# A change to a kernel

A Trainium2 kernel in raw Bass for eight cores. Each change is traced through the code before it is run; then its result is given, and at the end why.

## The inputs

From the reference program:

~~~python
kernel_name = 'mk_conv_preact_d4_conv_nchw128_921e75'
~~~

The reference program's inputs, by name, type and shape, before any split over the cores:

~~~text
x: float32 [4, 128, 128, 128]
L0_conv_ln_w: float32 [128]
L0_conv_ln_b: float32 [128]
L0_conv_W_in: float32 [512, 128]
L0_conv_conv_w: float32 [256, 4]
L0_conv_conv_b: float32 [256]
L0_conv_W_xproj: float32 [40, 256]
L0_conv_W_dt: float32 [256, 8]
L0_conv_b_dt: float32 [256]
L0_conv_A_log: float32 [256, 16]
L0_conv_D: float32 [256]
L0_conv_W_out: float32 [128, 256]
L1_conv_w_kg: float32 [36, 32, 3, 3]
L1_conv_b_kg: float32 [36]
L1_conv_w_pw: float32 [128, 32, 1, 1]
L1_conv_b_pw: float32 [128]
L2_conv_weight: float32 [8, 128, 128, 3, 3]
L2_conv_bias_e: float32 [8, 128]
L2_conv_fc_w: float32 [8, 128]
L2_conv_fc_b: float32 [8]
L2_conv_se_w1: float32 [16, 128]
L2_conv_se_w2: float32 [128, 16]
L3_conv_weight: float32 [128, 128, 3, 3]
L3_conv_conv_bias: float32 [128]
L3_conv_bias: float32 [1]
~~~

## The kernel

This version passes the check below. Parts that the changes do not touch are left out, as marked.

~~~python
from contextlib import ExitStack
import numpy as np
import concourse.bass as bass
from concourse import mybir
from concourse.bass import ds
F32 = mybir.dt.float32
F32R = mybir.dt.float32r
ALU = mybir.AluOpType
ACT = mybir.ActivationFunctionType
CORES = 8
BATCH, C, H, W = 4, 128, 128, 128
ROWS = 4
T = ROWS * W
# ... lines 14 to 16 left out
HALVES = 2
DS = 16
D_CONV = 4
QUADS = 4
STATES = 4
GROUPS = DS // STATES
UNITS = HALVES * GROUPS
NUNITS = UNITS * TILES
X_BUFS, DA_BANKS, ZS_BUFS, U_BUFS = 5, 3, 3, 2
# ... lines 26 to 28 left out
PAIRS = W // 2
# ... lines 30 to 41 left out
AT = {
    "norm_in": -12, "variance": -11, "xn": -10, "xc1": -10, "xc0": -9, "silu": -8,
    "xdbl": -7, "dt": -6, "delta": -5, "du": -4, "rep0": -4, "rep1": -2,
# ... lines 45 to 47 left out
FIRST, LAST = min(AT.values()), NUNITS - UNITS + max(AT.values())
def steps():
    return range(FIRST, LAST + 1)
def tile_at(w, stage):
    t, left = divmod(w - AT[stage], UNITS)
# ... lines 53 to 55 left out
def on_pool(q):
    return q % UNITS in (1, 3, 5)
POOLED = [sum(on_pool(j) for j in range(n)) for n in range(NUNITS + 1)]
# ... lines 59 to 62 left out
def held(q):
    return q % UNITS == UNITS - 1
def due(q):
    return q + 2 if on_pool(q) or held(q) else q + 1
def shape_tables():
# ... lines 68 to 72 left out
    for n in range(DS):
        state_sel[C_ROW + STATES * (n % STATES) + n // STATES, n] = 1.0
    sum_sel = np.kron(np.eye(C // QUADS), np.ones((STATES, 1)))
# ... lines 76 to 112 left out
def build(nc, io, out):
    ctx = ExitStack()
    with ctx:
        def sb(name, shape, dt=F32):
            return ctx.enter_context(nc.sbuf_tensor(name, shape, dt))
        def sem(name):
            return ctx.enter_context(nc.semaphore(name))
# ... lines 120 to 122 left out
        c_sel = sb("c_sel", [C, GROUPS, C])
        sum_sel = sb("sum_sel", [C, C // QUADS])
        hl = [sb(f"hl{p}", [C, T], F32R) for p in range(2)]
        w_c = sb("w_c", [C, D_CONV, HALVES * C])
# ... lines 127 to 131 left out
        a_neg = sb("a_neg", [C, UNITS * QUADS])
        state = sb("state", [C, UNITS * QUADS])
        cols = sb("cols", [C, 64])
        (ln_w, ln_b, eps_gn, b_kg, b_pw, b_e, b_l3, b_one) = (cols[:, k:k + 1] for k in range(8))
# ... lines 136 to 141 left out
        w_sum, u_bias = (cols[:, lo:lo + 8].rearrange("p (k h) -> p k h", h=HALVES) for lo in (40, 48))
# ... lines 143 to 156 left out
        def quads(n):
            return take(QUADS * n).rearrange("p (d t) -> p d t", d=QUADS)
        chain = [quads(T) for _ in range(X_BUFS)]
        delta_rep, du_rep = ([quads(T) for _ in range(HALVES)] for _ in range(2))
        b_sb = [take(T) for _ in range(GROUPS)]
        c_sb = {g: take(T) for g in (1, 3)}
        u, zs = [halves() for _ in range(U_BUFS)], [halves() for _ in range(ZS_BUFS)]
        delta, tmp = halves(), halves()
        du = tmp
        xn = take(T + D_CONV)[:, 0:T + D_CONV - 1]
        g_tile = xn[:, D_CONV - 1:]
# ... lines 168 to 170 left out
        conv_rows = arena0[:, 4 * C:4 * C + D_CONV * HALVES * C].rearrange("p (k c) -> p k c", k=D_CONV)
# ... lines 172 to 210 left out
        by_column = [v[:, 0:ROWS * PADW].rearrange("p (r w) -> p r w", r=ROWS) for v in v_parts]
        shift_rounded = v_parts[0][:, ROWS * PADW:ROWS * PADW + 3 * C].rearrange("p (k m) -> p k m", k=3)
        with nc.sbuf_tensor("over", [C, RING * TAPS * T], F32) as over:
            prods = [over[:, TAPS * T * p:TAPS * T * (p + 1)].rearrange("p (k t) -> p k t", k=TAPS) for p in range(2)]
            row_t, g_norm = ([over[:, T * (k + lo):T * (k + lo + 1)] for k in range(SPECTRUM_RING)]
                             for lo in (0, SPECTRUM_RING))
            dft_w = over[:, TAPS * T:TAPS * T + TILES * C].rearrange("p (t c) -> p t c", t=TILES)
            x_tap = prods[1]
        v_parts += [sb(f"v_part{2 + k}", [C, SIZE], F32R)[:, :] for k in range(2)]
        v_hl = [[transformed(v_parts[2 * p + k]) for k in range(2)] for p in range(2)]
        v_win = [transformed(v) for v in (sb("v_win", [C, SIZE])[:, :], dft_flat[:, 18 * C:18 * C + SIZE])]
        assert 3 * SIZE <= TAPS * T
        bank = [ctx.enter_context(nc.psum_tensor(f"bank{k}", [C, T], F32)) for k in range(8)]
        work0, work1 = bank[0], bank[1]
        da_ps, c_ps, mid_ps, y_ps = bank[0:DA_BANKS], bank[3], bank[4:6], bank[6:8]
        o_ps = bank[1:4] + bank[6:7]
        low_ps = bank[2:4]
        conv_ps = {2: ((bank[2], bank[3]), (bank[4], bank[5])), 3: ((bank[4], bank[5]), (bank[7], bank[0]))}
        names = """weights_in kernels_in late_in prep_pool prep_dve prep_pe prep_act
# ... lines 230 to 236 stand in the diff
            avg_ready se1_ps se1_ready se2_ps seexp_ready seadd_ready se_ready
            w_rounded w_split w_halved w_mixed win2 v_ready2 v_high2 v_low2 conv2_ready mid_ready2 mixed2 conv2_done x2_upd
            g3_upper g3_lower rowt_ps rowt_ready dftw_ps dftw_ready dftt_ready spec_ps
            xt_ready rot1_done o_ps o_ready ta_ready low_ps low_ready
            own_rows win3 v_ready3 v_high3 v_low3 conv3_ready mid_ready3 mixed3 conv3_done out_ready pads_done""".split()
        S = {n: sem(n) for n in names}
# ... lines 243 to 248 stand in the diff
        def tiles(tile, count=TILES):
            for i in range(count):
                tile(i, i % 2, min(i, 2), min(count - 1 - i, 2))
        loads = [
            (square[:, :], io["t_square"]), (w_in_raw, io["w_in"]), (conv_rows, io["conv_rows"].partition_broadcast(C)),
            (w_x[:, :, :], io["w_x"]), (w_dt[:, :, :], io["w_dt"]), (w_out[:, :, :], io["w_out"]),
            (a_neg[:, :], io["a_log"]), (conv_w, io["conv_w"]), (ln_w, io["ln_w"]), (ln_b, io["ln_b"]),
            (conv_b, io["conv_b"]), (dt_b, io["b_dt"]), (d_skip, io["d"]),
            (b_kg[0:36, :], io["b_kg"]), (b_kg[64:100, :], io["b_kg"]), (b_pw, io["b_pw"]),
            (b_e, io["b_e"]), (b_l3, io["b_l3"]), (b_one, io["b_one"].partition_broadcast(C)),
            (state_sel_raw, io["t_state_sel"]), (sum_sel[:, :], io["t_sum_sel"]),
        ]
        loaded = 16 * len(loads)
        late = [
            (w2, io["w2"]), (w3, io["w3"]), (se_w1, io["se_w1"]), (se_w2, io["se_w2"]),
            (tab_a, io["t_ta"]), (tab_b, io["t_tb"]), (fw, io["t_fw"]), (fh, io["t_fh"]),
            (rot, io["t_rot"].partition_broadcast(C)), (lower_half, io["lower_half"].partition_broadcast(C)),
        ]
        LATE = 16 * len(late)
# ... lines 268 to 273 stand in the diff
            sp.sem_inc(S["x1_upd"], RING)
            sp.sem_inc(S["prod1_ready"], BC_BANKS)
            for k in range(8):
                if k == 4:
                    sp.wait_ge(S["weights_in"], loaded)
                sp.dma_start(xres[:, W + 2048 * k:W + 2048 * (k + 1)],
                             io["x"][:, 2048 * k:2048 * (k + 1)]).then_inc(x_first[k], 16)
            def replicate(t, h, src, dst, signal):
# ... lines 282 to 287 stand in the diff
                    sp.dma_start(dst[s::STATES, :], part).then_inc(signal, 16)
            for w in steps():
                for g in range(GROUPS):
# ... lines 291 to 298 stand in the diff
                    if t is not None:
                        sp.wait_ge(S["dts_ready"], t + 1)
                        if t:
                            sp.wait_ge(S["pprod_ready"], pooled(UNITS * (t - 1) + GROUPS + g + 1))
# ... lines 303 to 316 stand in the diff
                sp.dma_start(dst, src).then_inc(S["kernels_in"], 16)
            sp.wait_ge(S["x0_upd"], TILES)
            for dst, src in late:
                sp.dma_start(dst, src).then_inc(S["late_in"], 16)
            for i in range(TILES):
                sp.wait_ge(S["dftw_ready"], i + 1)
                sp.dma_start(dft_wt[ROWS * i:ROWS * (i + 1), :, :], dft_w[:, i, :]).then_inc(S["dftt_ready"], 16)
            def store(i, p, seen, left):
                sp.wait_ge(S["out_ready"], i + 1)
                sp.dma_start(out[:, T * i:T * (i + 1)], out_buf[p]).then_inc(stored[p], 16)
            tiles(store, OWN)
            for p in range(2):
                sp.wait_ge(stored[p], 16 * (OWN // 2))
        @block.tensor
        def _(pe):
            def mm(dst, lhs, rhs, start=True, stop=True):
                return pe.matmul(dst, lhs, rhs, start=start, stop=stop)
            pe.wait_ge(S["weights_in"], loaded)
            for k in range(4):
                last_mm = mm(bank[2][:, k:k + 1], w_in_raw[:, C * k:C * (k + 1)], ln_b)
            last_mm.then_inc(S["prep_pe"], 1)
            def group_norm(layer):
                s = layer + 1
                pe.wait_ge(S["mv_ready"], s)
                mm(work0[:, 0:1], groupmat, mv[:, 0:1]).then_inc(S["gmean_ps"], 1)
# ... lines 342 to 348 stand in the diff
                pe.wait_ge(S["dts_ready"], t + 1)
                if vectored(q):
                    pe.wait_ge(S["prod_ready"], vectored(q))
                mm(c_ps[:, :], c_sel[:, k % GROUPS, :], dts[t % 2]).then_inc(S["cbc_ready"], 1)
            def skip(t, h):
                pe.wait_ge(S["u_ready"], HALVES * (t + 1))
                if t:
                    pe.wait_ge(S["gate_done"], HALVES * (t - 1) + h + 1)
                mm(y_ps[h][:, :], w_skip[:, h, :], u[t % U_BUFS][:, h, :], stop=False).then_inc(S["skip_done"], 1)
            def sums(q):
                h, n = divmod(q % UNITS, GROUPS)
                if on_pool(q):
                    pe.wait_ge(S["pprod_ready"], pooled(q + 1))
                else:
                    pe.wait_ge(S["prod_ready"], vectored(q + 1))
                for d in range(QUADS):
                    m = mm(y_ps[h][32 * d:32 * (d + 1), :], sum_sel[:, :], chain[q % X_BUFS][:, d, :],
                           start=False, stop=(n == GROUPS - 1))
                m.then_inc(S["sums_done"], 1)
            def convolved(t, h):
                pe.wait_ge(S["xn_ready"], t + 1)
                for k in range(D_CONV):
                    m = mm(mid_ps[h][:, :], w_c[:, k, C * h:C * (h + 1)], xn[:, k:k + T],
                           start=(k == 0), stop=(k == D_CONV - 1))
                m.then_inc(S["xc_ready"], 1)
            for w in steps():
                t = tile_at(w, "silu")
                if t is not None:
                    for n, h in enumerate((1, 0)):
# ... lines 378 to 384 stand in the diff
                        sums(q)
                for h in range(HALVES):
                    t = tile_at(w, f"skip{h}")
                    if t is not None:
                        skip(t, h)
                t = tile_at(w, "project")
                if t is not None:
                    pe.wait_ge(S["gate_done"], HALVES * (t + 1))
                    pe.wait_ge(S["delta_ready"], min(t + 3, TILES))
                    mm(mid_ps[1][:, :], ident, px(t), stop=False)
                    for h in range(HALVES):
                        m = mm(mid_ps[1][:, :], w_out[:, h, :], zs[t % ZS_BUFS][:, h, :], start=False, stop=(h == 1))
                    m.then_inc(S["proj_ready"], 1)
                t = tile_at(w, "norm_in")
                if t is not None:
                    pe.wait_ge(S["g_ready"], t + 1)
                    if t:
                        pe.wait_ge(S["delta_ready"], t)
                    mm(mid_ps[0][:, :], center, g_tile).then_inc(S["cen_ready"], 1)
                t = tile_at(w, "variance")
                if t is not None:
                    pe.wait_ge(S["sq_ready"], t + 1)
                    if t >= 3:
                        pe.wait_ge(S["x0_upd"], t - 2)
                    mm(mid_ps[1][:, :], meanmat, sq).then_inc(S["var_ready"], 1)
                for h in range(HALVES):
                    t = tile_at(w, f"xc{h}")
                    if t is not None:
                        convolved(t, h)
                t = tile_at(w, "xdbl")
                if t is not None:
                    pe.wait_ge(S["zs_ready"], HALVES * t + 1)
                    for h in range(HALVES):
                        m = mm(mid_ps[1][:, :], w_x[:, h, :], u[t % U_BUFS][:, h, :], start=(h == 0), stop=(h == 1))
                    m.then_inc(S["xdbl_ready"], 1)
                t = tile_at(w, "dt")
                if t is not None:
                    pe.wait_ge(S["zs_ready"], HALVES * (t + 1))
# ... lines 423 to 428 stand in the diff
                if ky == 0:
                    pe.wait_ge(S["win1"], t + 1)
                m = mm(bank[2][:, :].rearrange("p (r w) -> p r w", r=ROWS), w_kg[:, ky, :],
                       win[t % WINS1][:, ky:ky + ROWS, 1:W + 1], start=(ky == 0), stop=(ky == 2))
                if ky == 2:
                    m.then_inc(S["bycol_ps"], 1)
            def join_columns(t, part):
                pe.wait_ge(S["byhigh_ready" if part == 0 else "bylow_ready"], t + 1)
                for kx in range(3):
                    m = mm(bank[3][:, :].rearrange("p (r w) -> p r w", r=ROWS), shift_rounded[:, kx, :],
                           by_column[part][:, :, kx:kx + W], start=(part == 0 and kx == 0), stop=(part == 1 and kx == 2))
                if part == 1:
                    m.then_inc(S["kern_ready"], 1)
            def pointwise(t, p):
                pe.wait_ge(S["x1_upd"], t + 1)
                mm(bank[p][:, :], w_pw[:, :], prods[p][:, TAPS - 1, :], stop=False)
                pe.wait_ge(S["sump_ready"], t + 1)
                mm(bank[p][:, :], w_pw[:, :], prods[p][:, 0, :], start=False).then_inc(S["pw_ready"], 1)
# ... lines 447 to 456 left out
            for part in range(2):
                join_columns(0, part)
# ... lines 459 to 483 left out
            def conv(t, p, layer, stop=True):
# ... lines 485 to 487 left out
                for c in range(len(PRODUCTS)):
                    dst = conv_ps[layer][p][c // 2][:, ROWS * PAIRS * (c % 2):ROWS * PAIRS * (c % 2 + 1)]
                    for ky in range(3):
                        for w_part, x_part in ((0, 0), (0, 1), (1, 0)):
                            m = mm(dst.rearrange("p (r j) -> p r j", r=ROWS), w_hl[w_part][:, 3 * c + ky, :],
# ... lines 493 to 549 left out
                if seen == 2:
                    conv(t, p, 3, False)
                if left:
                    low_rows(t + 1, 1 - p)
                pe.wait_ge(S["low_ready"], t + 1)
                mm(conv_ps[3][p][0][:, :], low[p], tab_b, start=False).then_inc(S["conv3_ready"], 1)
            tiles(tile3, OWN)
        @block.scalar
        def _(act):
            act.wait_ge(S["prep_pool"], 1)
            for dst, src in loads:
                act.dma_start(dst, src).then_inc(S["weights_in"], 16)
            act.preload_act_table_set(LN_EXP)
            act.wait_ge(S["weights_in"], loaded)
            act.activation(a_neg[:, :], a_neg[:, :], ACT.Exp).then_inc(S["prep_act"], 1)
            def group_norm(layer):
                s = layer + 1
                act.wait_ge(S["gvar_ps"], s)
                act.activation(glog, work1[:, 0:1], ACT.Ln, bias=eps_gn).then_inc(S["glog_ready"], 1)
# ... lines 569 to 575 stand in the diff
                act.wait_ge(S["scan_ready"], QUADS * (q + 1))
                act.activation(state[:, QUADS * k:QUADS * (k + 1)].unsqueeze(2),
                               chain[q % X_BUFS][:, :, T - 1:T], ACT.Copy).then_inc(S["st_saved"], 1)
            def decay(i):
# ... lines 580 to 592 stand in the diff
                for n, h in enumerate((1, 0)):
                    act.wait_ge(S["xc_ready"], HALVES * t + n + 1)
                    first = D_CONV - 1 if t == 0 else 0
                    for c in range(first):
                        act.activation(u[t % U_BUFS][:, h, c:c + 1], mid_ps[h][:, c:c + 1], ACT.Silu,
                                       bias=u_bias[:, c, h:h + 1])
                    act.activation(u[t % U_BUFS][:, h, first:T], mid_ps[h][:, first:T], ACT.Silu,
                                   bias=u_bias[:, D_CONV - 1, h:h + 1]).then_inc(S["u_ready"], 1)
                if t >= ZS_BUFS:
                    act.wait_ge(S["proj_ready"], t - ZS_BUFS + 1)
                for n, h in enumerate((1, 0)):
                    act.wait_ge(S["z_ready"], HALVES * t + n + 1)
                    act.activation(zs[t % ZS_BUFS][:, h, :], mid_ps[h][:, :], ACT.Silu,
                                   bias=z_bias[:, h:h + 1]).then_inc(S["zs_ready"], 1)
                act.preload_act_table_set(LN_EXP)
            def after_decay(w, n):
                t = tile_at(w, "norm_in")
                if t is not None and n == 0:
                    act.wait_ge(S["gshift_ready"], 1)
                    if t:
                        act.wait_ge(S["xn_ready"], t)
                        act.wait_ge(S["z_ready"], HALVES * t)
                        act.activation(xn[:, 0:D_CONV - 1], xn[:, T:T + D_CONV - 1], ACT.Copy).then_inc(S["hist_done"], 1)
                        act.wait_ge(S["hist_done"], t)
                    act.activation(g_tile, px(t), ACT.Identity, scale=grstd, bias=gshift).then_inc(S["g_ready"], 1)
                if t is not None and n == 3:
# ... lines 619 to 621 left out
                if t is not None and n == 1:
                    act.wait_ge(S["var_ready"], t + 1)
                    act.activation(rs, mid_ps[1][:, :], ACT.Ln, bias=eps_gn).then_inc(S["lnv_ready"], 1)
                if t is not None and n == 2:
                    act.wait_ge(S["lnv_ready"], t + 1)
                    act.activation(rs, rs, ACT.Exp, scale=-0.5).then_inc(S["rs_ready"], 1)
                t = tile_at(w, "xdbl")
                if t is not None and n == 1:
                    act.wait_ge(S["xdbl_ready"], t + 1)
                    if t >= 2:
                        act.wait_ge(S["cbc_ready"], vectored(UNITS * (t - 1)))
                        for signal in (*b_in, *c_in.values()):
                            act.wait_ge(signal, spread_done * (t - 1))
                    act.activation(dts[t % 2], mid_ps[1][:, :], ACT.Copy).then_inc(S["dts_ready"], 1)
                t = tile_at(w, "project")
                if t is not None and n == 2:
                    keep_sum(t)
                t = tile_at(w, "stats")
                if t is not None and n == 2:
                    keep_squares(t)
# ... lines 642 to 648 stand in the diff
                    act.activation(mid_ps[n][:, :], mid_ps[n][:, :], ACT.Relu,
                                   bias=dt_b[:, n:n + 1]).then_inc(S["relu_done"], 1)
                if t is not None and n == 2:
                    act.wait_ge(S["abs_done"], HALVES * (t + 1))
                    act.activation(tmp, tmp, ACT.Exp, scale=-1.0).then_inc(S["exp_done"], 1)
                if t is not None and n == 3:
                    act.wait_ge(S["exp_done"], t + 1)
                    act.activation(tmp, tmp, ACT.Ln, bias=1.0).then_inc(S["sp_ready"], 1)
            def keep_sum(t):
                act.wait_ge(S["proj_ready"], t + 1)
                act.activation(px(t), mid_ps[1][:, :], ACT.Copy,
                               accum_out=tile_sums[:, 0, t:t + 1]).then_inc(S["x0_upd"], 1)
            def keep_squares(t):
                act.wait_ge(S["x0_upd"], t + 1)
                act.wait_ge(S["neg_ready"], 1)
                act.wait_ge(S["xn_ready"], min(t + 4, TILES))
                act.activation(sq, px(t), ACT.Square, bias=neg_mean,
                               accum_out=tile_sums[:, 1, t:t + 1]).then_inc(S["stats_done"], 1)
            for w in steps():
                q = unit(w)
                if q is not None:
                    save(q)
                t = tile_at(w, "silu")
                if t is not None:
                    gates(t)
                for n in range(QUADS):
                    i = QUADS * (w + 1) + DA_BANKS + n
                    if 0 <= i < QUADS * NUNITS:
# ... lines 677 to 686 left out
            def fill_window(dst, t):
                first, last = int(t == 0), WIN_ROWS - int(t == TILES - 1)
                for r in range(WIN_ROWS):
                    if not first <= r < last:
                        act.activation(dst[:, r, 1:W + 1], ident, ACT.Copy, scale=0.0)
                return act.activation(dst[:, first:last, 1:W + 1],
# ... lines 693 to 791 left out
                    high_products(t + 2, p, 3)
            tiles(tile3, OWN)
        @block.gpsimd
        def _(pool):
            pool.memset(ones[:, :], 1.0)
            pool.memset(cols[:, :], 0.0)
            pool.memset(state[:, :], 0.0).then_inc(S["prep_pool"], 1)
            pool.wait_ge(S["weights_in"], loaded)
            for k in range(GROUPS):
                pool.tensor_copy(c_sel[:, k, :].rearrange("p (r j) -> p r j", j=STATES),
                                 state_sel_raw[:, STATES * k:STATES * (k + 1)].unsqueeze(1).broadcast_to([C, 32, STATES]))
            for h in range(HALVES):
                pool.tensor_scalar(w_skip[:, h, :], ident, d_skip[:, h:h + 1], None, ALU.mult)
            pool.tensor_scalar(w_z[:, :], w_in_raw[:, 2 * C:4 * C], ln_w, None, ALU.mult)
            pool.tensor_tensor(w_c[:, :, :], conv_rows, w_in_raw[:, 0:2 * C].unsqueeze(1).broadcast_to(
                [C, D_CONV, HALVES * C]), ALU.mult).then_inc(S["prep_pool"], 1)
            pool.wait_ge(S["prep_pool"], 2)
            pool.tensor_scalar(w_c[:, :, :], w_c[:, :, :], ln_w, None, ALU.mult).then_inc(S["prep_pool"], 1)
            for w in steps():
# ... lines 811 to 823 stand in the diff
                                       b_sb[g].unsqueeze(1).broadcast_to([C, QUADS, T]),
                                       ALU.mult).then_inc(S["drive_ready"], 1)
                q = unit(w)
                if q is not None and on_pool(q):
                    t, k = divmod(q, UNITS)
                    g = k % GROUPS
                    pool.wait_ge(c_in[g], spread_done * (t + 1))
                    pool.wait_ge(S["st_saved"], q + 1)
                    x = chain[q % X_BUFS]
                    pool.tensor_tensor(x, x, c_sb[g].unsqueeze(1).broadcast_to([C, QUADS, T]),
                                       ALU.mult).then_inc(S["pprod_ready"], 1)
            def tile1(t, p, seen, left):
                pr = prods[p]
                for half in range(2):
                    pool.wait_ge(S["prod1_ready"], TAPS * t + 4 * (half + 1) + BC_BANKS)
                    lo = 4 * half
                    pool.tensor_tensor(pr[:, lo:lo + 2, :], pr[:, lo:lo + 2, :], pr[:, lo + 2:lo + 4, :],
                                       ALU.add).then_inc(S["addp_done"], 1)
                pool.wait_ge(S["addp_done"], 3 * t + 2)
# ... lines 843 to 847 left out
            def transform(t, p, layer):
# ... lines 849 to 851 left out
                even, odd = (win[p][:, :, lo:lo + W].rearrange("p r (j c) -> p r j c", c=2)[:, :, :, 0] for lo in (2, 1))
                first, third = (win[p][:, :, lo:lo + W].rearrange("p r (j c) -> p c r j", c=2) for lo in (0, 2))
# ... lines 854 to 863 left out
            pool.wait_ge(S["late_in"], LATE)
            pool.wait_ge(S["o_ready"], 1)
            def phases(t, p):
                if t >= 2:
                    pool.wait_ge(S["low_ps"], t - 1)
                pool.tensor_tensor(ta[p], tab_a[:, ds(32 * t, 32)], ones[:, 0:1].broadcast_to([C, 32]),
                                   ALU.mult).then_inc(S["ta_ready"], 1)
            phases(0, 0)
            def tile3(t, p, seen, left):
                if left:
                    phases(t + 1, 1 - p)
                if left == 2:
                    transform(t + 2, p, 3)
            tiles(tile3, OWN)
        @block.vector
        def _(dve):
            def tile_stats(i):
                dve.bn_stats(stats[:, i, :], px(i)).then_inc(S["stats_done"], 1)
            def prepare():
# ... lines 883 to 889 stand in the diff
                dve.tensor_copy(w_sum[:, 0, :], conv_w[:, :, D_CONV - 1]).then_inc(done, 1)
                for k in range(1, D_CONV):
                    dve.wait_ge(done, k)
                    dve.tensor_tensor(w_sum[:, k, :], w_sum[:, k - 1, :], conv_w[:, :, D_CONV - 1 - k],
                                      ALU.add).then_inc(done, 1)
                dve.wait_ge(done, D_CONV)
                dve.tensor_tensor(u_bias, w_sum, x_bias.unsqueeze(1).broadcast_to([C, D_CONV, HALVES]),
                                  ALU.mult).then_inc(done, 1)
                dve.wait_ge(done, D_CONV + 1)
                dve.tensor_tensor(u_bias, u_bias, conv_b.unsqueeze(1).broadcast_to([C, D_CONV, HALVES]), ALU.add)
                dve.wait_ge(S["prep_act"], 1)
                dve.tensor_scalar(a_neg[:, :], a_neg[:, :], -1.0, None, ALU.mult).then_inc(done, 1)
# ... lines 902 to 910 stand in the diff
            def moments():
                done = S["totals_ready"]
                dve.tensor_reduce(totals, tile_sums[:, :, :], mybir.AxisListType.X, ALU.add).then_inc(done, 1)
                dve.wait_ge(done, 1)
                dve.tensor_scalar(mv, totals, 1.0 / (H * W), None, ALU.mult).then_inc(done, 1)
                dve.wait_ge(done, 2)
                dve.tensor_tensor(dmean, mv[:, 0:1], neg_mean, ALU.add).then_inc(done, 1)
                dve.wait_ge(done, 3)
                dve.tensor_scalar(neg_dmean, dmean, -1.0, None, ALU.mult).then_inc(done, 1)
                dve.wait_ge(done, 4)
                dve.scalar_tensor_tensor(out=mv[:, 1:2], in0=dmean, scalar=neg_dmean, in1=mv[:, 1:2], op0=ALU.mult,
                                         op1=ALU.add).then_inc(S["mv_ready"], 1)
            def group_norm(layer):
                s = layer + 1
                dve.wait_ge(S["stats_done"], TILES * s)
                dve.memset(spare, 0.0)
                if layer == 1:
                    moments()
# ... lines 929 to 932 left out
                dve.tensor_copy(gmean, work0[:, 0:1]).then_inc(S["gmean_ready"], 1)
                dve.wait_ge(S["gmean_ready"], 2 * s - 1)
                dve.tensor_tensor(dmean, mv[:, 0:1], gmean, ALU.subtract).then_inc(S["gmean_ready"], 1)
                dve.wait_ge(S["gmean_ready"], 2 * s)
                dve.scalar_tensor_tensor(out=gvar, in0=dmean, scalar=dmean, in1=mv[:, 1:2], op0=ALU.mult,
                                         op1=ALU.add).then_inc(S["gvar_ready"], 1)
                dve.wait_ge(S["grstd_ready"], s)
                dve.scalar_tensor_tensor(out=gshift, in0=gmean, scalar=-1.0, in1=grstd, op0=ALU.mult,
                                         op1=ALU.mult).then_inc(S["gshift_ready"], 1)
            def normalise(dst, src):
                return dve.tensor_scalar(dst, src, gmean, grstd, ALU.subtract, ALU.mult)
            def window(i, p, counter):
                normalise(win[p][:, :, 1:W + 1],
                          px(i, 6, 1).rearrange("p (r w) -> p r w", r=6)).then_inc(S[counter], 1)
            def pad_rows():
                for r in (0, H + 1):
                    dve.tensor_scalar(xres[:, W * r:W * (r + 1)], ident, 0.0, gmean, ALU.mult,
                                      ALU.add).then_inc(S["pads_done"], 1)
# ... lines 951 to 964 stand in the diff
                dve.tensor_tensor_scan(x, da_ps[i % DA_BANKS][:, :], x,
                                       state[:, QUADS * k + d:QUADS * k + d + 1],
                                       ALU.mult, ALU.add).then_inc(S["scan_ready"], 1)
            def read_out(q):
                dve.wait_ge(S["cbc_ready"], vectored(q + 1))
                dve.wait_ge(S["st_saved"], q + 1)
                x = chain[q % X_BUFS]
                dve.tensor_tensor(x, x, c_ps[:, :].unsqueeze(1).broadcast_to([C, QUADS, T]),
                                  ALU.mult).then_inc(S["prod_ready"], 1)
            def after_scan(w, d):
                t = tile_at(w, "xn")
                if t is not None and d == 1:
                    dve.wait_ge(S["rs_ready"], t + 1)
                    dve.wait_ge(S["cen_ready"], t + 1)
                    dve.tensor_tensor(xn[:, D_CONV - 1:], mid_ps[0][:, :], rs, ALU.mult).then_inc(S["xn_ready"], 1)
                t = tile_at(w, "delta")
# ... lines 981 to 990 stand in the diff
                    read_out(q)
                q = unit(w)
                if q is not None and not on_pool(q) and not held(q) and d == (2 if q % UNITS == 0 else 3):
                    read_out(q)
            for w in steps():
                for d in range(QUADS):
                    q = unit(w + 1)
                    if q is not None:
                        scan(q, d)
                    after_scan(w, d)
                for h in range(HALVES):
                    t = tile_at(w, f"gate{h}")
                    if t is not None:
                        dve.wait_ge(S["sums_done"], UNITS * t + GROUPS * (h + 1))
                        dve.wait_ge(S["zs_ready"], HALVES * (t + 1))
                        z = zs[t % ZS_BUFS][:, h, :]
                        dve.tensor_tensor(z, y_ps[h][:, :], z, ALU.mult).then_inc(S["gate_done"], 1)
            group_norm(1)
# ... lines 1009 to 1014 left out
            for part in range(2):
                for column in (0, W + 1):
                    dve.tensor_copy(by_column[part][:, :, column:column + 1],
                                    win[0][:, 0:ROWS, 0:1])
            dve.tensor_copy(tap_sel[:, :, :].rearrange("p k (g m) -> p k g m", g=4),
                            kernel_sel[:, :].rearrange("p (g k) -> p k g", g=4).unsqueeze(3).broadcast_to(
# ... lines 1021 to 1048 left out
            def tile1(t, p, seen, left):
                if seen == 2:
                    dve.wait_ge(S["pw_ready"], t - 1)
                for k in range(TAPS):
                    dve.wait_ge(S["bc_ready"], TAPS * t + k + 1)
                    dve.tensor_tensor(prods[p][:, k, :].rearrange("p (r w) -> p r w", r=ROWS),
                                      bank[4 + (TAPS * t + k) % BC_BANKS][:, :].rearrange("p (r w) -> p r w", r=ROWS),
                                      win[t % WINS1][:, k // 3:k // 3 + ROWS, k % 3:k % 3 + W],
                                      ALU.mult).then_inc(S["prod1_ready"], 1)
# ... lines 1058 to 1080 left out
            dve.tensor_tensor(avg, dmean, grstd, ALU.mult).then_inc(S["avg_ready"], 1)
# ... lines 1082 to 1085 left out
            def outputs(t, p, layer, bias):
                product = [b[:, lo:lo + ROWS * PAIRS] for b in conv_ps[layer][p] for lo in (0, ROWS * PAIRS)]
# ... lines 1088 to 1096 left out
            def update2(t, p):
                dve.wait_ge(S["conv2_done"], 2 * t + 2)
                dve.wait_ge(S["win2"], min(t + 2, TILES))
                dve.scalar_tensor_tensor(out=px(t), in0=gated[p], scalar=se, in1=px(t), op0=ALU.mult,
# ... lines 1101 to 1131 left out
            def take_half(lo, hi):
                own = OWN * T
                dve.copy_predicated(xres[:, lo:hi], lower_half.bitcast(mybir.dt.int32).broadcast_to([C, hi - lo]),
                                    xres[:, own + lo:own + hi]).then_inc(S["own_rows"], 1)
# ... lines 1136 to 1157 left out
            def rotate(dst, src, axis, k):
                cos, sin = (rot[:, T * (2 * axis + a):T * (2 * axis + a + 1)] for a in range(2))
                x4, s4, r4 = (v.rearrange("p (y r x) -> p y r x", y=MODES, r=2) for v in (src, sin, rot_tmp))
                for r in range(2):
                    dve.tensor_tensor(r4[:, :, r, :], x4[:, :, 1 - r, :], s4[:, :, r, :], ALU.mult)
                dve.tensor_tensor(dst, src, cos, ALU.mult).then_inc(S["rot1_done"], 1)
                dve.wait_ge(S["rot1_done"], k)
                dve.tensor_tensor(dst, dst, rot_tmp, ALU.add).then_inc(S["xt_ready"], 1)
# ... lines 1166 to 1187 left out
def kernel(**inputs):
# ... lines 1189 to 1197 left out
    a_log = x["L0_conv_A_log"].reshape(HALVES, QUADS, 32, GROUPS, STATES).transpose(2, 4, 0, 3, 1).reshape(C, -1)
    dt_cols, bc_cols = x["L0_conv_W_xproj"].T[:, 0:8], x["L0_conv_W_xproj"].T[:, 8:40]
    b_cols, c_cols = (v.reshape(HALVES * C, GROUPS, STATES).transpose(0, 2, 1).reshape(HALVES * C, DS)
# ... lines 1201 to 1211 left out
    arrays = {
        "w_in": x["L0_conv_W_in"].T, "w_x": halves(w_x),
        "w_dt": np.pad(x["L0_conv_W_dt"].T.reshape(8, HALVES, C), ((0, C - 8), (0, 0), (0, 0))), "w_out": halves(x["L0_conv_W_out"].T),
        "a_log": a_log, "conv_w": halves(x["L0_conv_conv_w"]), "conv_rows": x["L0_conv_conv_w"].T.reshape(1, D_CONV, -1),
# ... lines 1216 to 1243 left out
    done = run_bass_kernel_spmd(nc, in_maps, core_ids=list(range(CORES)))
    y = np.empty((BATCH, C, SPLIT, OWN * T), np.float32)
    for core in range(CORES):
        image, half = divmod(core, SPLIT)
        y[image, :, half] = done.results[core]["out"]
    return y.reshape(BATCH, C, H, W)
~~~

## The check

Each version is built for the chip and then run in the instruction-level simulator with its race detector on. The run must end, and the outputs must be finite and agree with the reference within bounds. A version can fail by a data race, a semaphore race, a deadlock, NaN or inf, wrong values, a read of memory that it has not written, or a refusal by the build. The simulator fills memory that was never written with NaN and refuses most reads of bytes that still belong to an earlier tile.

## Change 1, to the kernel above

~~~diff
--- before.py
+++ after.py
@@ -230,7 +230,7 @@
             stats_done neg_ready totals_ready mv_ready gmean_ps gmean_ready gvar_ready gvar_ps glog_ready grstd_ready
             gshift_ready g_ready cen_ready sq_ready var_ready lnv_ready rs_ready hist_done xn_ready
             xc_ready z_ready u_ready zs_ready xdbl_ready dts_ready dt_ready abs_done relu_done exp_done
-            sp_ready delta_ready du_ready skip_done cbc_ready drive_ready da_ready
+            sp_ready delta0_ready du0_ready drive0_ready delta_ready du_ready skip_done cbc_ready drive_ready da_ready
             scan_ready st_saved prod_ready pprod_ready sums_done gate_done proj_ready x0_upd
             selectors win1 bycol_ps byhigh_ready bylow_ready kern_ready kh_ready kl_ready bc_ready prod1_ready addp_done
             sump_ready pw_ready x1_upd
@@ -243,6 +243,7 @@
         x_first = [sem(f"x_first{k}") for k in range(8)]
         delta_in, du_in = ([sem(f"{n}_in{h}") for h in range(HALVES)] for n in ("delta", "du"))
         b_in, c_in = [sem(f"b_in{g}") for g in range(GROUPS)], {g: sem(f"c_in{g}") for g in c_sb}
+        delta_first, du_first = ([sem(f"{n}_first{d}") for d in range(QUADS)] for n in ("delta", "du"))
         stored = [sem(f"stored{p}") for p in range(2)]
         def px(i, rows=ROWS, up=0):
             return xres[:, ds(W * (1 - up) + T * i, rows * W)]
@@ -268,6 +269,8 @@
         kernels = [(kernel_sel, io["t_kernel_sel"]), (w_kg, io["w_kg"]), (shift_sel, io["t_shift_sel"]), (w_pw, io["w_pw"])]
         KERNELS_IN = 16 * len(kernels)
         rep_done, spread_done = 16 * QUADS, 16 * STATES
+        def replicated(h, n):
+            return rep_done * (n - 1 if h == 0 else n)
         block = ctx.enter_context(nc.Block())
         @block.sync
         def _(sp):
@@ -282,6 +285,13 @@
                 for d in range(QUADS):
                     part = src[32 * d:32 * (d + 1), h, :].unsqueeze(1).broadcast_to([32, STATES, T])
                     sp.dma_start(dst[h][:, d, :], part).then_inc(signal[h], 16)
+            def replicate_first():
+                for d in range(QUADS):
+                    for src, dst, ready, signal in ((delta, delta_rep, "delta0_ready", delta_first),
+                                                    (du, du_rep, "du0_ready", du_first)):
+                        sp.wait_ge(S[ready], 1)
+                        part = src[32 * d:32 * (d + 1), 0, :].unsqueeze(1).broadcast_to([32, STATES, T])
+                        sp.dma_start(dst[0][:, d, :], part).then_inc(signal[d], 16)
             def spread(dst, t, row, signal):
                 for s in range(STATES):
                     part = dts[t % 2][row + STATES * s:row + STATES * s + 1, :].unsqueeze(1).broadcast_to([1, 32, T])
@@ -291,8 +301,10 @@
                     t = tile_at(w, f"b{g}")
                     if t is not None:
                         sp.wait_ge(S["dts_ready"], t + 1)
+                        if t == 1 and g == 0:
+                            sp.wait_ge(S["drive0_ready"], QUADS)
                         if t:
-                            sp.wait_ge(S["drive_ready"], UNITS * (t - 1) + GROUPS + g + 1)
+                            sp.wait_ge(S["drive_ready"], UNITS * (t - 1) + GROUPS + g)
                         spread(b_sb[g], t, B_ROW + g, b_in[g])
                 for g in c_sb:
                     t = tile_at(w, f"c{g}")
@@ -303,14 +315,16 @@
                         spread(c_sb[g], t, C_ROW + g, c_in[g])
                 for h in range(HALVES):
                     t = tile_at(w, f"rep{h}")
-                    if t is not None:
+                    if t == 0 and h == 0:
+                        replicate_first()
+                    elif t is not None:
                         sp.wait_ge(S["delta_ready"], t + 1)
                         if t:
                             sp.wait_ge(S["da_ready"], QUADS * (UNITS * (t - 1) + GROUPS * (h + 1)))
                         replicate(t, h, delta, delta_rep, delta_in)
                         sp.wait_ge(S["du_ready"], t + 1)
                         if t:
-                            sp.wait_ge(S["drive_ready"], UNITS * (t - 1) + GROUPS * (h + 1))
+                            sp.wait_ge(S["drive_ready"], UNITS * (t - 1) + GROUPS * (h + 1) - 1)
                         replicate(t, h, du, du_rep, du_in)
             sp.wait_ge(S["xc_ready"], HALVES * TILES)
             for dst, src in kernels:
@@ -342,7 +356,6 @@
                 pe.wait_ge(S["gvar_ready"], s)
                 mm(work1[:, 0:1], groupmat, gvar).then_inc(S["gvar_ps"], 1)
             group_norm(0)
-            pe.wait_ge(S["prep_dve"], D_CONV + 2)
             pe.wait_ge(S["prep_pool"], 3)
             def bcast_c(q):
                 t, k = divmod(q, UNITS)
@@ -378,7 +391,7 @@
                         pe.wait_ge(S["u_ready"], HALVES * t + n + 1)
                         mm(mid_ps[h][:, :], w_z[:, C * h:C * (h + 1)], xn[:, D_CONV - 1:]).then_inc(S["z_ready"], 1)
                 q = unit(w)
-                if q is not None and not on_pool(q):
+                if q and not on_pool(q):
                     bcast_c(q)
                 for q in (w - 2, w - 1):
                     if unit(q) is not None and due(q) == w:
@@ -423,6 +436,8 @@
                     pe.wait_ge(S["dts_ready"], t + 1)
                     for h in range(HALVES):
                         mm(mid_ps[h][:, :], w_dt[:, h, :], dts[t % 2]).then_inc(S["dt_ready"], 1)
+                if w == AT["delta"]:
+                    bcast_c(0)
             pe.wait_ge(S["kernels_in"], KERNELS_IN)
             group_norm(1)
             def by_columns(t, ky):
@@ -569,7 +584,6 @@
                 act.wait_ge(S["glog_ready"], s)
                 act.activation(grstd, glog, ACT.Exp, scale=-0.5).then_inc(S["grstd_ready"], 1)
             group_norm(0)
-            act.wait_ge(S["prep_dve"], D_CONV + 2)
             act.wait_ge(S["prep_pool"], 3)
             def save(q):
                 k = q % UNITS
@@ -580,13 +594,18 @@
                 q, d = divmod(i, QUADS)
                 t, k = divmod(q, UNITS)
                 h = k // GROUPS
-                act.wait_ge(delta_in[h], rep_done * (t + 1))
+                if i < QUADS:
+                    act.wait_ge(delta_first[d], 16)
+                else:
+                    act.wait_ge(delta_in[h], replicated(h, t + 1))
                 if i >= DA_BANKS:
                     act.wait_ge(S["scan_ready"], i - DA_BANKS + 1)
                 act.activation(da_ps[i % DA_BANKS][:, :], delta_rep[h][:, d, :], ACT.Exp,
                                scale=a_neg[:, QUADS * k + d:QUADS * k + d + 1]).then_inc(S["da_ready"], 1)
             def gates(t):
                 act.preload_act_table_set(SILU)
+                if t == 0:
+                    act.wait_ge(S["prep_dve"], D_CONV + 2)
                 if t >= U_BUFS:
                     act.wait_ge(S["skip_done"], HALVES * (t - U_BUFS + 1))
                     act.wait_ge(S["du_ready"], t - U_BUFS + 1)
@@ -642,7 +661,10 @@
                 t = tile_at(w, "dt")
                 if t is not None and n < HALVES:
                     if t:
-                        act.wait_ge(du_in[n], rep_done * t)
+                        act.wait_ge(du_in[n], replicated(n, t))
+                    if t == 1 and n == 0:
+                        for d in range(QUADS):
+                            act.wait_ge(du_first[d], 16)
                     act.wait_ge(S["dt_ready"], HALVES * t + n + 1)
                     act.activation(tmp[:, n, :], mid_ps[n][:, :], ACT.Abs, bias=dt_b[:, n:n + 1]).then_inc(S["abs_done"], 1)
                     act.wait_ge(S["abs_done"], HALVES * t + n + 1)
@@ -811,13 +833,18 @@
                 t = tile_at(w, "du")
                 if t is not None:
                     pool.wait_ge(S["delta_ready"], t + 1)
-                    pool.tensor_tensor(du, delta, u[t % U_BUFS], ALU.mult).then_inc(S["du_ready"], 1)
+                    lo = int(t == 0)
+                    pool.tensor_tensor(du[:, lo:HALVES, :], delta[:, lo:HALVES, :], u[t % U_BUFS][:, lo:HALVES, :],
+                                       ALU.mult).then_inc(S["du_ready"], 1)
                 q = unit(w + 2)
-                if q is not None:
+                if q:
                     t, k = divmod(q, UNITS)
                     h, g = divmod(k, GROUPS)
                     pool.wait_ge(b_in[g], spread_done * (t + 1))
-                    pool.wait_ge(du_in[h], rep_done * (t + 1))
+                    pool.wait_ge(du_in[h], replicated(h, t + 1))
+                    if q == 1:
+                        for d in range(QUADS):
+                            pool.wait_ge(du_first[d], 16)
                     if q >= X_BUFS:
                         pool.wait_ge(S["sums_done"], q - X_BUFS + 1)
                     pool.tensor_tensor(chain[q % X_BUFS], du_rep[h],
@@ -883,7 +910,6 @@
                 done = S["prep_dve"]
                 dve.wait_ge(S["weights_in"], loaded)
                 dve.wait_ge(S["prep_pe"], 1)
-                dve.memset(eps_gn, 1e-5)
                 dve.tensor_copy(x_bias, bank[2][:, 0:2])
                 dve.tensor_copy(z_bias, bank[2][:, 2:4])
                 dve.tensor_tensor(b_l3, b_l3, b_one, ALU.add)
@@ -902,9 +928,9 @@
                 dve.wait_ge(done, D_CONV + 2)
                 dve.wait_ge(S["prep_pool"], 3)
                 dve.memset(xn[:, 0:D_CONV - 1], 0.0)
+            dve.wait_ge(S["weights_in"], loaded)
+            dve.memset(eps_gn, 1e-5)
             for k in range(8):
-                if k == 6:
-                    prepare()
                 dve.wait_ge(x_first[k], 16)
                 for j in range(4):
                     tile_stats(4 * k + j)
@@ -951,14 +977,18 @@
                 dve.wait_ge(S["pads_done"], WINS1 + 2)
             group_norm(0)
             dve.tensor_scalar(neg_mean, gmean, -1.0, None, ALU.mult).then_inc(S["neg_ready"], 1)
-            done = S["prep_dve"]
-            dve.wait_ge(S["prep_pe"], 1)
+            prepare()
             def scan(q, d):
                 k = q % UNITS
                 i = QUADS * q + d
+                if q == 0:
+                    dve.wait_ge(b_in[0], spread_done)
+                    dve.wait_ge(du_first[d], 16)
+                    dve.tensor_tensor(chain[0][:, d, :], du_rep[0][:, d, :], b_sb[0], ALU.mult).then_inc(S["drive0_ready"], 1)
+                    dve.wait_ge(S["drive0_ready"], d + 1)
                 dve.wait_ge(S["da_ready"], i + 1)
-                if d == 0:
-                    dve.wait_ge(S["drive_ready"], q + 1)
+                if q and d == 0:
+                    dve.wait_ge(S["drive_ready"], q)
                     if q >= UNITS:
                         dve.wait_ge(S["st_saved"], q - UNITS + 1)
                 x = chain[q % X_BUFS][:, d, :]
@@ -981,10 +1011,17 @@
                 if t is not None and d == 1:
                     dve.wait_ge(S["relu_done"], HALVES * (t + 1))
                     dve.wait_ge(S["sp_ready"], t + 1)
+                    if t == 1:
+                        for n in range(QUADS):
+                            dve.wait_ge(delta_first[n], 16)
                     for h in range(HALVES):
                         if t:
-                            dve.wait_ge(delta_in[h], rep_done * t)
+                            dve.wait_ge(delta_in[h], replicated(h, t))
                         a = dve.tensor_tensor(delta[:, h, :], mid_ps[h][:, :], tmp[:, h, :], ALU.add)
+                        if t == 0 and h == 0:
+                            a.then_inc(S["delta0_ready"], 1)
+                            dve.wait_ge(S["delta0_ready"], 1)
+                            dve.tensor_tensor(du[:, 0, :], delta[:, 0, :], u[0][:, 0, :], ALU.mult).then_inc(S["du0_ready"], 1)
                     a.then_inc(S["delta_ready"], 1)
                 q = unit(w - 1)
                 if q is not None and held(q) and d == 0:
~~~

### Trace

1. The diff, hunk by hunk.
 - Names: adds `delta0_ready`, `du0_ready`, `drive0_ready`. Lists: adds `delta_first[0..3]`, `du_first[0..3]`.
 - `replicated(h, n)`: 64*(n-1) for h=0, 64*n for h=1.
 - SP: `replicate_first` for tile 0, half 0. The b and du waits on `drive_ready` drop by one, and `b0` of tile 1 also waits on `drive0_ready`.
 - PE: the `prep_dve` wait goes. `bcast_c(0)` moves to the end of step -5 (bank 3).
 - ACT: the `prep_dve` wait moves into `gates(0)`. `decay` and the abs stage use the new counts.
 - Pool: tile 0 `du` covers half 1 only, and the drive of unit 0 is dropped.
 - DVE: the `eps_gn` memset goes early and `prepare()` moves after `group_norm(0)`. DVE makes du half 0 of tile 0 and the drive of unit 0.

2. Semaphore budget. The printed `names` come to 111, and the lists to 8+4+6+2 = 20, giving 131. Adding 11 makes 142, and the Trainium skill's overview gives the 256 on the core, of which some are reserved. Room likely remains.

3. `eps_gn`. Pool clears `cols` before `prep_pool` 1, the ACT queue loads into `cols` afterwards, and DVE waits `weights_in >= loaded` before its memset. ACT first reads it in `Ln` behind `gvar_ps`, which follows DVE's later `gvar_ready`. The DVE to PE to ACT chain orders the read.

4. Does late `prepare()` leave a reader early? It makes x_bias, z_bias, u_bias, b_l3, a_neg and xn[:,0:3].
 - u_bias and z_bias are read in `gates`, where t == 0 waits `prep_dve` 6. The increments are 4 (w_sum), 1 (u_bias mult) and 1 (a_neg), so 6 is reached.
 - The u_bias add has no increment of its own but precedes the a_neg op on DVE's queue, which the skill's PSUM page calls strict FIFO.
 - a_neg is read by `decay(0)` at w=-2, after `gates(0)` at w=-8 on ACT.
 - xn[:,0:3] is read by `convolved(0)` behind `xn_ready` 1, which DVE increments after the memset.
 
 All are covered.

5. Bank 2. `prepare` now reads `bank[2][:, 0:4]` after group norm. Could something overwrite it first? `group_norm` uses banks 0 and 1, and the PE steps use banks 3 to 7. The first writer of bank 2 is ACT's `decay(2)` at w=-2, behind the `prep_dve` wait in `gates(0)`. That wait implies the copies are finished, so there is neither overwrite nor collision.

6. Could ACT overwrite arena data at w=-12, now that its `prep_dve` wait is gone? It writes `g_tile` after `prep_pool` 3 (Pool's reads finished) and `gshift_ready` 1. The latter follows `gmean_ps`, which is behind the PE prep matmuls; the TensorE page says matmuls complete in order. DVE's memset covers columns 0:3 and `g_tile` starts at column 3, so they are disjoint. The placement of `conv_w` and the small columns is in left-out lines, and nothing printed makes them overlap.

7. Does `prepare` create a cycle? It waits on `weights_in`, `prep_pe`, `prep_act` and `prep_pool` 3. Pool reaches 3 from `weights_in` alone, ACT reaches `prep_act` before group norm, and PE gives `prep_pe` first. ACT in `gates(0)` waits for DVE, which needs nothing from that step. No cycle.

8. Tile 0 delta on DVE at w=-5. It waits `relu_done` 2 and `sp_ready` 1, writes delta[:,0] = mid_ps[0] + tmp[:,0], increments `delta0_ready` and waits for it. It then writes du[:,0] = delta*u[0].
 - `du = tmp`: is tmp[:,0] still needed? Its only reader was the preceding add, now complete. tmp[:,1] is untouched for h=1.
 - u[0] was written by ACT before its later `sp_ready` increment, in FIFO order.
 - `a` is rebound at h=1, so `delta_ready` still gets one increment per tile.
 - Pool then writes du[:,1:2] after `delta_ready` 1, disjoint from du[:,0]. Shapes agree at [C,1,T].

9. Reuse of these sources.
 - ACT abs for t=1, n=0 rewrites tmp[:,0]. It waits `replicated(0,1)` = 0 and all four `du_first` at 16. For n=1 the count is 64.
 - DVE delta at t=1 waits all `delta_first`.
 - At t=2, `replicated(0,2)` = 64 is exactly the tile 1 replication. At the last tile, n = TILES-1 requires TILES-2 replications for half 0, which is the number made since tile 0.
 - u[0] is rewritten by `gates(2)` at w=8, after ACT's `du_first` waits at w=2, which imply the DVE read.

10. `replicate_first` at w=-4: SP waits `delta0_ready` and `du0_ready`, both given by DVE at w=-5. Each DMA has its own semaphore, so 16 means landed. Shapes match `replicate`.

11. Decay. i=0..3 wait `delta_first[d]`. For i=4..15 the wait is 0, but ACT has already waited for all four quads. Unit 4 waits `delta_in[1]` 64; unit 8 waits `delta_in[0]` 64. Correct data in each case.

12. Drive of unit 0. `scan(0,d)` waits `b_in[0]` 64 and `du_first[d]`, writes chain[0][:,d], waits `drive0_ready` d+1, then waits `da_ready` and scans. Operands are [C,T] in SBUF starting at partition 0, so VectorE's quadrant hang does not arise. Any older arena readers of chain[0] are behind `prep_pool` 3 and `prep_pe`, waited for in `prepare`. The Pool state memset is behind the same wait.

13. Pool counts. Unit q now brings `drive_ready` to q. Scan waits q: unit 1 needs 1, unit 8 needs 8, the last needs NUNITS-1, which is the total. Pool at q=1 waits `du_first`. At q=5 it reuses chain[0] behind `sums_done` 1, which follows the unit 0 read-out.

14. SP overwrites. b of g at t=1 waits 4+g, i.e. unit 4+g is driven; g=0 also waits `drive0_ready` 4 for DVE's read. du_rep[0] at t=1 waits 3, i.e. units 1..3. What covers DVE's unit 0 read? In the same call SP waited `da_ready` 16. Decay 15 waits `scan_ready` 13, so scan 12 is complete and the unit 0 drives with it. For h=1 the wait is 7, i.e. unit 7.

15. `bcast_c(0)` at w=-5: `dts_ready` 1 comes from ACT at w=-7. Bank 3 has no earlier user in the steps, and cbc order stays 0, 2, 4. `if q and not on_pool(q)` excludes both None and 0, so nothing is issued twice. Read-out of unit 0 waits `cbc_ready` 1, which is met.

16. Weighing. No count is off by one and no cycle appears. The riskiest new access is the tile 1 DMA over du_rep[0] against DVE's unit 0 read, closed by `da_ready` 16 through `scan_ready` 13. Next is du[:,0] written into tmp, closed by `dve.wait_ge(S["delta0_ready"], 1)`. The remaining doubt is the left-out column and arena layout. The forecast is a pass.

Verdict before the run: it passes the check (chance of passing: 89 in 100).

### Result

The version passed the check. It also gave the right result on a Trainium2 chip.

## Why change 1 passed

A near version failed with a semaphore race:

~~~text
SemaphoreRace: DVE (I-16709) waits for semaphore $144 drive_ready >= 1, which can be met by Pool (I-14713) (incremented it to 1) and also by DVE (I-16705) (incremented it to 4): on hardware the wait may pass after either.
~~~

From that version to this one:

~~~diff
--- before.py
+++ after.py
@@ -302,6 +302,8 @@
                     if t is not None:
                         sp.wait_ge(S["dts_ready"], t + 1)
+                        if t == 1 and g == 0:
+                            sp.wait_ge(S["drive0_ready"], QUADS)
                         if t:
-                            sp.wait_ge(S["drive_ready"], UNITS * (t - 1) + GROUPS + g + 1)
+                            sp.wait_ge(S["drive_ready"], UNITS * (t - 1) + GROUPS + g)
                         spread(b_sb[g], t, B_ROW + g, b_in[g])
                 for g in c_sb:
@@ -323,5 +325,5 @@
                         sp.wait_ge(S["du_ready"], t + 1)
                         if t:
-                            sp.wait_ge(S["drive_ready"], UNITS * (t - 1) + GROUPS * (h + 1))
+                            sp.wait_ge(S["drive_ready"], UNITS * (t - 1) + GROUPS * (h + 1) - 1)
                         replicate(t, h, du, du_rep, du_in)
             sp.wait_ge(S["xc_ready"], HALVES * TILES)
@@ -983,10 +985,9 @@
                     dve.wait_ge(b_in[0], spread_done)
                     dve.wait_ge(du_first[d], 16)
-                    dve.tensor_tensor(chain[0][:, d, :], du_rep[0][:, d, :], b_sb[0], ALU.mult).then_inc(
-                        S["drive_ready" if d == QUADS - 1 else "drive0_ready"], 1)
-                    dve.wait_ge(S["drive0_ready"], min(d + 1, QUADS - 1))
+                    dve.tensor_tensor(chain[0][:, d, :], du_rep[0][:, d, :], b_sb[0], ALU.mult).then_inc(S["drive0_ready"], 1)
+                    dve.wait_ge(S["drive0_ready"], d + 1)
                 dve.wait_ge(S["da_ready"], i + 1)
-                if d == (QUADS - 1 if q == 0 else 0):
-                    dve.wait_ge(S["drive_ready"], q + 1)
+                if q and d == 0:
+                    dve.wait_ge(S["drive_ready"], q)
                     if q >= UNITS:
                         dve.wait_ge(S["st_saved"], q - UNITS + 1)
~~~

The easiest place to break is the drive of unit 0, now made by DVE while Pool makes units 1 onward. The rule, from the message, is that a wait must not be one that an increment it did not count can also meet, unless that increment is ordered after the wait or after the increments that the wait counted.

In the near version the last quad of unit 0 incremented `drive_ready`, the semaphore Pool also increments. DVE then waited `drive_ready >= 1` before its scan. The message shows Pool's first increment meeting that wait, while DVE's own increment brought the count to 4. So three Pool drives had been counted by then, and the wait did not prove that quad 3 was written. The Vector page says consecutive DVE ops do not make a read after a write safe, so the scan could read stale data; that was not run on a chip.

Here all four quads use `.then_inc(S["drive0_ready"], 1)` and `dve.wait_ge(S["drive0_ready"], d + 1)`. DVE alone raises it, so each count names one write. `drive_ready` now has only Pool's increments, unit q bringing it to q. The thresholds follow: `dve.wait_ge(S["drive_ready"], q)`, `GROUPS + g`, and `GROUPS * (h + 1) - 1`. SP's `drive0_ready` wait of 4 covers DVE's read of `b_sb[0]`, which Pool's count no longer reports.

The trace in hindsight. The forecast was right. Steps 12 to 14 decided it: `drive0_ready` d+1, `drive_ready` equal to q, and the SP thresholds 4+g, 3 and 7. The semaphore total is 111 + 20 + 11 = 142, and decay 15 does wait for `scan_ready` 13.

The gap is that no step checks which engines increment each semaphore, although some steps name a producer. Step 13 checks the values of `drive_ready` but not that Pool is its only producer, which is what separates this version from the near one. Step 16 ranks the `du_rep[0]` rewrite as riskiest instead.

Step 6 leaned on left-out layout lines. The pass settles that doubt for this version.

To carry over. When part of a job moves to another engine, give its completions their own semaphore unless they are ordered with the old increments or every wait counts all of both, then re-derive every threshold on the old one and check that each increment a wait did not count is ordered after that wait or after the increments it counted.
